# A change to a kernel

A Trainium2 kernel in raw Bass. Each change is traced through the code before it is run; then its result is given, and at the end why.

## The inputs

From the reference program:

~~~python
kernel_name = 'mk_decoder_postln_d1_seqx_r8_0944d7'
~~~

The reference program's inputs, by name, type and shape:

~~~text
x: float32 [4, 256, 256]
ctx_1024: float32 [4, 256, 128]
L0_attn_wq: float32 [256, 256]
L0_attn_bq: float32 [256]
L0_attn_wk: float32 [256, 256]
L0_attn_bk: float32 [256]
L0_attn_wv: float32 [256, 256]
L0_attn_bv: float32 [256]
L0_attn_wg: float32 [256, 256]
L0_attn_bg: float32 [256]
L0_attn_wo: float32 [256, 256]
L0_attn_bo: float32 [256]
L0_attn_gn_w: float32 [256]
L0_attn_gn_b: float32 [256]
L0_attn_gamma: float32 [16]
L0_xattn_in_proj_w: float32 [256, 128]
L0_xattn_conv_w: float32 [256, 4]
L0_xattn_conv_b: float32 [256]
L0_xattn_x_proj_w: float32 [40, 256]
L0_xattn_dt_proj_w: float32 [256, 8]
L0_xattn_dt_proj_b: float32 [256]
L0_xattn_A_log: float32 [256, 16]
L0_xattn_D: float32 [256]
L0_ffn_Wg: float32 [8, 256]
L0_ffn_W1: float32 [896, 256]
L0_ffn_W2: float32 [256, 896]
L0_ffn_W3: float32 [896, 256]
L0_ffn_A1: float32 [8, 32, 256]
L0_ffn_B1: float32 [8, 896, 32]
L0_ffn_A2: float32 [8, 32, 896]
L0_ffn_B2: float32 [8, 256, 32]
L0_ffn_A3: float32 [8, 32, 256]
L0_ffn_B3: float32 [8, 896, 32]
~~~

## The kernel

This version passes the check below. Parts that the changes do not touch are left out, as marked.

~~~python
import concourse.bass as bass
from concourse import mybir
from contextlib import ExitStack
B, S, H = 4, 256, 256
P = 128
NT, NH2 = S // P, H // P
HEADS, DH = 16, 16
GH = P // DH
DI, DS, DR, DC = 256, 16, 8, 4
E, R, F = 8, 32, 896
FM = F // P
EPS = 1e-5
NR = 2 * E + 2
UN = 2
UNITS = 2 * DS // UN
RING = 4
# ... lines 17 to 19 left out
for _n, _w in (("bq", 2), ("bk", 2), ("bg", 2), ("gnw", 2), ("gnb", 2), ("cw", 2 * DC), ("cb", 2),
               ("dtb", 2), ("D", 2), ("alog", 2 * DS)):
# ... lines 22 to 28 left out
    _at += _w
NFFW = _at
SPLIT = ("W1", "W3", "B1", "B3")
BLOCK = F // 2
BLOCKS = len(SPLIT) * 2 * F // BLOCK
PER_W = 2 * F // BLOCK
FF_PIECES = [("W1",), ("W3",), ("B3",), ("A1", "A3"), ("A2",), ("W2",), ("B2",)]
# ... lines 36 to 42 stand in the diff
    r1_ready=7, r1_pow=1, r1_shift=1, r2_shift=1, x1_ready=2, z_tanh=1, r2_ready=9, r2_pow=1, x2_ready=2, x2T_ready=2,
    lg_ready=1, lg_exp=1, rt_step=19,
    xf_filled=14, a_filled=2, rtT_ready=1, mk_ready=2, rw_ready=1, keep_ready=1, mk1_ready=1,
    xl_ready=1, am_ready=4, amh_ready=4, aml_ready=2, aml_pool=2,
    th_ready=14, s_ready=14, q3_ready=14, xs_ready=7, xsum_ready=7, xs_used=14,
    a2_ready=3, down_done=1, r3_ready=8, r3_pow=1, y_shift=1, y_ready=2,
# ... lines 49 to 59 stand in the diff
    uses = []
    for i in range(SLOTS):
        s, r = turn(i)
        if i == 11:
            uses += [("X2", 0)]
        if s < B and r % 2 == 0:
            uses += [("SC", PAIRS * s + 2 * r + w) for w in range(4)]
        if r == 0:
            uses += [("KN", s)] if s < B else []
            uses += [("GATE", s - 1)] if s <= B else []
            uses += [("OUT", s - 2)] if s > 1 else []
        if r == 1:
            uses += [("V", s)] if s < B else []
            uses += [("MEAN", s - 1)] if s <= B else []
        if r == 2:
            uses += [("VAR", s - 1)] if 0 < s <= B else []
            uses += [("Q", s + 1)] if 0 < s < B - 1 else []
        if r == 3:
            uses += [("KV", s)] if s < B else []
            uses += [("K", s + 1)] if s + 1 < B else []
        uses += {9: [("Z", 0)], 11: [("LG", 0), ("IN", 1)], 12: [("A1", 0), ("A3", 0)],
                 13: [("RT", 0), ("DBL", 1), ("MK", 0), ("MD", 0)], 15: [("DT", 1), ("RW", 0)]}.get(i, [])
    return uses
ROTATED = gen_order()
STAGED = [("OUT", B - 1)]
for _b in range(1, B):
    _n = [_b + 1] if _b + 1 < B else []
    STAGED += [("Z", _b)] + [("IN", n) for n in _n] + [("X2", _b), ("LG", _b)] + [("DBL", n) for n in _n] + [("A1", _b), ("RT", _b)]
    STAGED += [("DT", n) for n in _n] + [(name, _b) for name in ("MK", "MD", "A3", "RW")]
GEN = [(name, b) for name, b, _ in PRELUDE] + ROTATED + STAGED
SCORED = ROTATED.index(("SC", PAIRS * B - 1))
OWN_BANK = {("X2", 0): 5, ("A1", 0): 5, ("A3", 0): 2, ("VAR", B - 1): 0, ("RW", 0): 2}
LATE_BANK = {"VAR": 2, "KV": 3, "RT": 4, "DBL": 3, "MK": 0, "MD": 1, "GATE": 4, "OUT": 1, "MEAN": 0, "DT": 0}
LATE = [use for use in ROTATED[SCORED + 1:] if use not in OWN_BANK]
def bank_of(k, use):
    if use in OWN_BANK:
# ... lines 96 to 102 stand in the diff
EMPTIED = dict(IN=("conv_in", 3), Q=("q_ready", 2), K=("k_ready", 2), V=("v_ready", 4), DBL=("dbl_ready", 1),
               KN=("kd_ready", 1), DT=("dt_parts", 4), GATE=("gate_lin", 2), KV=("kv_ready", 1), MEAN=("gn_step", 6),
               VAR=("gn_step", 9), OUT=("r1_ready", 1), Z=("zT_ready", 1), X2=("xl_ready", 1), LG=("lg_ready", 1),
               A1=("am_ready", 3), A3=("am_ready", 4), RT=("rtT_ready", 1), MK=("mk_ready", 1), MD=("mk_ready", 2),
               RW=("rw_ready", 1))
def emptied(use):
    name, b = use
    if name == "SC":
# ... lines 111 to 113 left out
    earlier = [k for k in range(n) if GEN_AT[k] == at]
# ... lines 115 to 128 left out
def decoder_layer(nc, x, xT, ctxT, vec, rows, gammas, wattn, wssm, wdt, wroute, wff, wsp, out):
# ... lines 130 to 134 left out
    with ExitStack() as ctx:
# ... lines 136 to 139 left out
        bc_dram = nc.dram_tensor("bc_dram", (B, 2 * DS, S), f32, kind="Internal").ap()
# ... lines 141 to 145 left out
        wssm_sb = sb("wssm_sb", P, DI + 2 * (DR + 2 * DS))
# ... lines 147 to 166 left out
        nega = sb("nega", P, 2, DS)
        slots8 = sb("slots8", P, E)
        mhalf = sb("mhalf", P, 2)
# ... lines 170 to 177 left out
        dbl = sb("dbl", DR + 2 * DS, S)
        yT = sb("yT", P, 2, S)
        dt_w = sb("dt_w", P, 2, S)
        brow = sb("brow", P, 2, UN, S)
        crow = sb("crow", P, 2, UN, S)
        decay = sb("decay", P, 2, UN, S)
        ring = sb("ring", P, RING, UN, S)
# ... lines 185 to 192 left out
        x1 = sb("x1", P, B, NT, H)
        kT = sb("kT", P, 2, S)
        keysT = [kT[:], x1[:, B - 1]]
# ... lines 196 to 204 left out
        gst = sb("gst", P, 2, 6)
# ... lines 206 to 214 left out
        gshift = sb("gshift", P, 2)
# ... lines 216 to 247 left out
        spread_raw = x1[0:NR, B - 2:].rearrange("p b t h -> p (b t h)")[:, 0:5 * P]
# ... lines 249 to 261 left out
        st3, ve3, mv3, rs3, nm3 = st1, ve1, mv1, rs1, nm1
        yo = keep
        gen = [ps(f"gen{i}", P, 512) for i in range(2)]
        xf = [ps(f"xf{i}", P, 2, S) for i in range(2)]
        a2p = [ps(f"a2p{i}", P, 2, S) for i in range(2)]
        ret = ps("ret", P, 2, S)
# ... lines 268 to 274 stand in the diff
        for n in ("gen_filled", "w_vec", "w_rows", "w_gamma", "w_attn", "w_ssm", "w_dt", "w_route", "w_ff",
                  "pool_const", "dve_const", "act_const", "mask_step", "spread_const", "w_raw0", "w_raw1", "w_rawb", "act_high",
                  "w_low", "c_first0", "c_first1", "first_out"):
            sem[n] = ctx.enter_context(nc.semaphore(n))
        block = ctx.enter_context(nc.Block())
        def raw_block(w, c):
# ... lines 281 to 287 stand in the diff
        def du_of(b):
            return xpad[:, :, DC - 1:] if b == 0 else decay[:, 0]
        def tanh_of(b):
            return ring[:, 1] if b < 2 else vpad[:, 0]
        def log_of(b):
            return yT[:] if b < 2 else gth[:]
        def positive_of(b):
            return ring[:, 3] if b < 2 else vpad[:, 1]
        def zs_of(b):
            return x2[:] if b == 0 else q_sb[:]
        def gen_ready(eng, name, b):
            eng.wait_ge(sem["gen_filled"], FILLED[name, b])
            return gens[GEN_AT[FILLED[name, b] - 1]]
        def need(eng, name, b, n):
            value = b * PER[name] + n
            if value > 0:
# ... lines 304 to 317 stand in the diff
            return ap.rearrange("p (t n) -> p t n", n=n)
        def batches(eng, first, stage):
            first(0, 1)
            for b in range(1, B):
                stage(b, b - 1, b + 1 if b + 1 < B else None)
            stage(None, B - 1, None)
        @block.sync
        def _(sp):
# ... lines 326 to 329 left out
            def second_projection(w):
                if w == 3:
                    sp.wait_ge(sem["c_first0"], 16)
                    need(sp, "du_ready", 0, 1)
# ... lines 334 to 340 left out
            def spread(b):
# ... lines 342 to 344 left out
                for c in range(DS // UN):
                    need(sp, "drive_ready", b, max(2 * c - 2, 0))
                    sp.dma_start(brow[:, c % 2], of(bc_dram, b)[c * UN:(c + 1) * UN].partition_broadcast(P)
                                 ).then_inc(sem[f"b_in{c % 2}"], 16)
                    need_out(sp, b, max(2 * c - 2, 0))
                    sp.dma_start(crow[:, c % 2], of(bc_dram, b)[DS + c * UN:DS + (c + 1) * UN].partition_broadcast(P)
                                 ).then_inc(sem[f"c_in{c % 2}"], 16)
            def context(b):
                sp.wait_ge(sem["gen_filled"], FILLED["IN", b - 1])
# ... lines 354 to 368 left out
            for k, (s0, s1) in enumerate(((0, 2 * UN), (2 * UN, DS))):
                sp.dma_start(brow[:, k], of(bc_dram, 0)[k * UN:(k + 1) * UN].partition_broadcast(P)
                             ).then_inc(sem[f"b_in{k}"], 16)
                sp.dma_start(first_c[:, s0:s1], of(bc_dram, 0)[DS + s0:DS + s1].partition_broadcast(P)
                             ).then_inc(sem[f"c_first{k}"], 16)
# ... lines 374 to 392 left out
        def _(pool):
# ... lines 394 to 401 left out
            pool.memset(mhalf[:], -0.5).then_inc(pc, 1)
            pool.memset(decay[:], 0.0).then_inc(pc, 1)
# ... lines 404 to 424 left out
            def inputs(b):
                need(pool, "dt_step", b, 4)
                need(pool, "drive_ready", b, 0)
                pool.tensor_tensor(du_of(b), delta_of(b), u[:], ALU.mult).then_inc(sem["du_ready"], 1)
            def drive_unit(b, i):
                j, c = i % 2, i // 2
                if i == 0:
                    need(pool, "du_ready", b, 1)
                if j == 0:
                    need(pool, f"b_in{c % 2}", b, 16 * (c // 2 + 1))
                if i >= RING:
                    need(pool, "y_part", b, i - RING + 2)
                else:
                    need(pool, "y_part", b, 0)
                pool.tensor_tensor(ring[:, i % RING], du_of(b)[:, j].unsqueeze(1).broadcast_to([P, UN, S]),
                                   brow[:, c % 2], ALU.mult).then_inc(sem["drive_ready"], 1)
# ... lines 441 to 445 left out
            def decayed_queries(s):
# ... lines 447 to 449 left out
                else:
                    need(pool, "av_done", s - 1, 2)
                pool.tensor_tensor(qd[:], q_sb[:, :, P:], qdec[:], ALU.mult).then_inc(sem["qd_ready"], 1)
            def bias(s):
                if s == 0:
                    pool.wait_ge(sem["w_rows"], 16)
                need(pool, "xn_in", s, 16)
                pool.tensor_tensor(xb[:], xn_sb[:], bo_row.unsqueeze(1).broadcast_to([P, NT, H]), ALU.add
                                   ).then_inc(sem["xb_ready"], 1)
# ... lines 459 to 470 stand in the diff
                pool.tensor_tensor(x1[:, s], x1[:, s], gate[:], ALU.mult).then_inc(sem["ro_ready"], 1)
            def second_masks(b):
                need(pool, "am_ready", b, 4)
                mkT = mkTs[b % 2]
                for i in (2, 3):
                    need(pool, "amh_ready", b, i + 1)
# ... lines 477 to 479 left out
                pool.tensor_tensor(mkT[:, 1], mkT[:, 0], mkT[:, 1], ALU.add).then_inc(sem["mk1_ready"], 1)
            def first(b, nb):
                drive_unit(b, 0)
                drive_unit(b, 1)
                decayed_queries(0)
                bias(0)
                split_low(0, 0)
                split_low(0, 1)
                for i in range(SLOTS):
                    s, r = turn(i)
# ... lines 490 to 497 stand in the diff
                        root(s - 2, ve1, rs1, "r1_ready", 7, "r1_pow")
                    if r == 2 and 0 < s <= B:
                        root(s - 1, gvar, grs, "gn_step", 9, "gn_pow")
                    if r == 3 and 0 < s <= B:
                        gated(s - 1)
                    if r == 3 and 1 < s < B:
                        bias(s - 1)
# ... lines 505 to 513 left out
                    if i == 17:
                        bias(B - 1)
            def stage(b, fb, nb):
                for n, (m, k) in enumerate(MAIN):
# ... lines 518 to 521 left out
                    if b is not None:
                        for i in SCANS[n]:
                            if i + 2 < UNITS:
                                drive_unit(b, i + 2)
                    if k == 1:
# ... lines 527 to 531 left out
                        pool.tensor_tensor(xs[:, n % 4], fq[:, m % 2], ratioT[:], ALU.mult).then_inc(sem["xs_ready"], 1)
                        early = MAIN.index((m, 0))
                        need(pool, "xs_ready", fb, m + 1)
                        pool.tensor_tensor(xsums[m], xs[:, early % 4], xs[:, n % 4], ALU.add
# ... lines 536 to 549 left out
        def _(act):
            act.wait_ge(sem["w_vec"], 16)
            act.activation(nega[:], v_("alog").rearrange("p (j n) -> p j n", j=2), ACT.Exp).then_inc(sem["act_const"], 1)
            act.wait_ge(sem["dve_const"], 3)
            act.wait_ge(sem["pool_const"], 1)
            def decays(b, i):
                j, c = i % 2, i // 2
                if i == 0:
# ... lines 558 to 564 stand in the diff
                    need(act, *emptied(previous(1, GEN.index(("Z", 1)))))
# ... lines 566 to 576 stand in the diff
                                   ).then_inc(sem["decay_ready"], 1)
            def bank(b, name):
                return v3(gen_ready(act, name, b), S)
            def conv_input(b):
                g = bank(b, "IN")
                if b == 1:
                    need(act, "drive_ready", b, 0)
                act.activation(xpad[:, :, DC - 1:], g, ACT.Copy).then_inc(sem["conv_in"], 1)
                for j in range(2):
                    act.activation(cv[:, j], g[:, j], ACT.Identity, bias=cbh[:, j:j + 1],
                                   scale=cwh[:, j, DC - 1:DC]).then_inc(sem["conv_in"], 1)
# ... lines 588 to 591 left out
            def queries(s):
                g = bank(s, "Q")
                need(act, "qd_ready", s, 0)
                for t in range(2):
                    act.activation(q_sb[:, t], g[:, t], ACT.Identity, bias=v_("bq")[:, t:t + 1]).then_inc(sem["q_ready"], 1)
            def keys(s):
                g = bank(s, "K")
                for t in range(2):
                    act.activation(keysT[s % 2][:, t], g[:, t], ACT.Identity, bias=v_("bk")[:, t:t + 1]
                                   ).then_inc(sem["k_ready"], 1)
            def low_rank(b):
                g = bank(b, "DBL")
                need(act, "bc_out", b, 0)
                act.activation(dbl[:], g[0:DR + 2 * DS, 0], ACT.Copy).then_inc(sem["dbl_ready"], 1)
            def positive(b, g):
                for j in range(2):
                    act.activation(positive_of(b)[:, j], g[:, j], ACT.Relu, bias=v_("dtb")[:, j:j + 1]).then_inc(sem["dt_parts"], 1)
            def softplus_exp(b):
                g = bank(b, "DT")
                if b == 1:
                    need(act, "r2_ready", b - 1, 2)
                for j in range(2):
                    act.activation(log_of(b)[:, j], g[:, j], ACT.Abs, bias=v_("dtb")[:, j:j + 1]).then_inc(sem["dt_parts"], 1)
                positive(b, g)
                need(act, "dt_parts", b, 2)
                act.activation(tanh_of(b), log_of(b), ACT.Exp, scale=-1.0).then_inc(sem["dt_exp"], 1)
            def softplus_log(b):
                need(act, "dt_exp", b, 1)
                act.activation(log_of(b), tanh_of(b), ACT.Ln, bias=1.0).then_inc(sem["dt_log"], 1)
            def gate_tanh(s):
                g = bank(s, "GATE")
                need(act, "ro_ready", s, 0)
                for t in range(2):
                    act.activation(glin[:, t], g[:, t], ACT.Identity, bias=bgh[:, t:t + 1], scale=0.5
# ... lines 626 to 628 left out
            def start_y(b):
                if b > 0:
                    need(act, "r2_ready", b - 1, 2)
                for j in range(2):
                    act.activation(yT[:, j], u[:, j], ACT.Copy, scale=v_("D")[:, j:j + 1]).then_inc(sem["y_init"], 1)
            def z_columns(b):
                g = bank(b, "Z")
                need(act, "y_part", b, 1)
                act.activation(zT[:], g, ACT.Copy, scale=0.5).then_inc(sem["zT_ready"], 1)
            def attended(s):
                need(act, "r1_shift", s, 1)
                for t in range(NT):
                    act.activation(x1[:, s, t], xb[:, t], ACT.Identity, bias=nm1[:, t:t + 1], scale=rs1[:, t:t + 1]
# ... lines 642 to 645 left out
            def am_high(fb, which):
                for i in which:
# ... lines 648 to 650 left out
                    act.activation(am[:, 0, AM_ORDER[i]], am_full[:, AM_ORDER[i]], ACT.Copy).then_inc(sem["amh_ready"], 1)
            def masked(s, t):
                if s > 0:
                    act.wait_ge(sem["gen_filled"], FILLED["SC", PAIRS * (s - 1) + 4 * t + 3])
                need(act, "q_ready", s, t + 1)
                for a in range(2):
                    last = act.activation(qm[:, t, a], q_sb[:, t], ACT.Copy, scale=parity[:, a:a + 1])
                last.then_inc(sem["qm_ready"], 1)
            def split_high(w, c):
                if c == 0:
                    if w == 3:
                        act.wait_ge(sem["w_rawb"], 16 * PER_W)
                    else:
                        act.wait_ge(sem[f"w_raw{w % 2}"], 32 if w == 2 else 16)
                act.activation(wflat[:, 0, w, c * BLOCK:(c + 1) * BLOCK], raw_block(w, c), ACT.Copy
                               ).then_inc(sem["act_high"], 1)
            def drive_rows(b, c):
# ... lines 668 to 677 stand in the diff
                if b > 0:
                    need(act, "qd_ready", B, 0)
                act.activation(zs_of(b), x1[:, b], ACT.Tanh, scale=0.5).then_inc(sem["z_tanh"], 1)
            def first(b, nb):
                conv_input(b)
                conv_tanh(b)
                queries(0)
# ... lines 685 to 691 left out
                act.activation(spreadw[:].rearrange("q i p -> q (i p)"), spread_raw, ACT.Copy).then_inc(sem["spread_const"], 1)
                act.activation(le[:, 0, 0:2], mhalf[:], ACT.Exp).then_inc(sem["act_const"], 1)
# ... lines 694 to 702 left out
                for i in range(SLOTS):
# ... lines 704 to 706 left out
                    for unit in FIRST_UNITS.get(i, ()):
                        if 0 < unit < UNITS - 2:
                            decays(b, unit + 2)
                        if unit % 2 == 0 and unit // 2 + 2 < UNITS // 2:
                            drive_rows(b, unit // 2 + 2)
                    if r == 3 and 0 < s <= B:
                        norm_lin(s - 1)
# ... lines 714 to 719 stand in the diff
                    if r == 2 and s + 1 < B:
                        queries(s + 1)
                    if r == 3 and s + 1 < B:
                        masked(s + 1, 0)
                        keys(s + 1)
                    if i in HIGH_ACT:
                        split_high(*HIGH_ACT[i])
# ... lines 727 to 754 left out
            def normed(b):
                need(act, "r2_shift", b, 1)
                for t in range(NT):
                    act.activation(x2[:, t], r2[:, t], ACT.Identity, bias=nm[:, t:t + 1], scale=rs[:, t:t + 1]
                                   ).then_inc(sem["x2_ready"], 1)
            def turned(b):
                g = bank(b, "X2")
                act.activation(x2T[:], g, ACT.Copy).then_inc(sem["x2T_ready"], 1)
            def rounded(b):
                g = bank(b, "X2")
                act.activation(x2ss[b % 2][:, 0], g, ACT.Copy).then_inc(sem["x2T_ready"], 1)
# ... lines 766 to 768 left out
            def routed(b):
                g = gen_ready(act, "RT", b)
                act.activation(rtT[:], g[0:NR, 0:S], ACT.Copy).then_inc(sem["rtT_ready"], 1)
            def spread(b):
                if b == 0:
                    act.wait_ge(sem["w_low"], 2 * PER_W)
                for i, name in enumerate(("MK", "MD")):
                    act.activation(mkTs[b % 2][:, i], bank(b, name), ACT.Copy).then_inc(sem["mk_ready"], 1)
            def ratios(b):
                need(act, "xs_ready", b, 0)
                g = gen_ready(act, "RW", b)
                act.activation(ratioT[:], g[:, 0:S], ACT.Copy).then_inc(sem["rw_ready"], 1)
            def finished(fb):
                need(act, "y_shift", fb, 1)
                for t in range(NT):
                    act.activation(yo[:, t], r3[:, t], ACT.Identity, bias=nm3[:, t:t + 1], scale=rs3[:, t:t + 1]
# ... lines 785 to 787 left out
            def stage(b, fb, nb):
                for n in range(len(MAIN)):
# ... lines 790 to 793 left out
                    act.activation(fth[:, n % 2], xf[XF_BANK[n]][:, 0], ACT.Tanh, scale=0.5
                                   ).then_inc(sem["th_ready"], 1)
                    if b is not None:
                        for i in SCANS[n]:
                            if i + 2 < UNITS:
# ... lines 799 to 807 left out
                    if n == 4:
                        need(act, "r3_ready", fb, 0)
                        need(act, "y_out", fb, 0)
                        act.activation(keep[:], x2[:], ACT.Copy).then_inc(sem["keep_ready"], 1)
# ... lines 812 to 844 left out
        def _(pe):
# ... lines 846 to 856 left out
            def xf_free(fb, n):
                m, k = MAIN[n]
                if k == 1:
                    need(pe, "q3_ready", fb, MAIN.index((m, 0)) + 1)
                elif m >= 2:
                    need(pe, "q3_ready", fb, MAIN.index((m - 2, 1)) + 1)
# ... lines 863 to 873 left out
            def context(b):
                need(pe, "ctx_in", b, 16)
                g = v3(gen_use("IN", b), S)
# ... lines 877 to 879 left out
            def low_rank(b):
                g = v3(gen_use("DBL", b), S)
                need(pe, "u_ready", b, 1)
                for j in range(2):
                    last = mm(g[0:DR + 2 * DS, 0], w_xp[:, j], u[:, j], start=(j == 0), stop=(j == 1))
                last.then_inc(sem["gen_filled"], 1)
            def step_size(b):
                g = v3(gen_use("DT", b), S)
# ... lines 888 to 891 left out
            def token_values(s):
                g = v3(gen_use("V", s), H)
# ... lines 894 to 897 left out
            def token_keys(s):
                g = v3(gen_use("KN", s), H)
# ... lines 900 to 917 left out
            def start_y(b, fb):
                need(pe, "y_init", b, 2)
                if fb is not None:
                    need(pe, "am_ready", fb, 3)
                for j in range(2):
                    last = flip_add(slice(j * P, (j + 1) * P), yT[:, j], j == 0, False)
# ... lines 924 to 930 stand in the diff
                for s in range(UN):
                    last = flip_add(slice(j * P, (j + 1) * P), ring[:, i % RING, s], False, i >= UNITS - 2 and s == UN - 1)
                last.then_inc(sem["y_part"], 1)
            def base(fb, n):
                m, k = MAIN[n]
                xf_free(fb, n)
# ... lines 937 to 940 left out
                for half in range(2):
                    for t in range(2):
                        for i, (wp, xp) in enumerate(PARTS):
                            mm(xf[XF_BANK[n]][:, half], wsplit[:, wp, half, t, m * P:(m + 1) * P], x2ss[fb % 2][:, xp, t],
                               start=(half == 0 and t == 0 and i == 0), stop=False)
            def hidden(fb, n, based):
# ... lines 947 to 949 left out
                o = xf[XF_BANK[n]]
# ... lines 951 to 965 left out
            def shrink(fb, n):
                m, k = MAIN[n]
                if k == 0:
                    need(pe, "q3_ready", fb, n + 1)
                else:
                    need(pe, "xs_ready", fb, m + 1)
                if n == 0:
# ... lines 973 to 978 stand in the diff
                last.then_inc(sem["xs_used"], 1)
            def down(fb, m):
                need(pe, "xsum_ready", fb, m + 1)
                if m == 0:
                    if fb > 0:
                        need(pe, "r3_ready", fb - 1, 2)
                    else:
                        need(pe, "ro_lin", B - 1, 2)
                for t in range(NT):
                    mm(ret[:, t], xsums[m][:, t * P:(t + 1) * P], W2[:, m], start=(m == 0 and t == 0), stop=False)
# ... lines 989 to 994 left out
            def scores(s, t):
# ... lines 996 to 998 left out
                banks = [gen_use("SC", PAIRS * s + 4 * t + w) for w in range(4)]
                for chunk in range(2):
                    cs = slice(chunk * P, (chunk + 1) * P)
                    for w in range(4):
                        rows_ = slice(32 * w, 32 * w + 32)
                        done = mm(banks[w][:, chunk * S:(chunk + 1) * S].rearrange("p (a i) -> p a i", a=2),
                                  keysT[s % 2][rows_, t, cs], qm[rows_, t, :, cs], start=True, stop=True)
# ... lines 1006 to 1016 stand in the diff
                    for p_ in range(2):
                        for w in range(4):
                            last = mm(o[32 * w:32 * w + 32, t, cs],
                                      vpad[:, chunk, p_, t * P + 32 * w:t * P + 32 * w + 32], sc[:, w, 2 * chunk + p_],
                                      start=(t == 0 and chunk == 0 and p_ == 0), stop=(p_ == 1 and chunk == 0))
                if t == 1:
# ... lines 1023 to 1026 left out
                last.then_inc(sem["av_done"], 1)
# ... lines 1028 to 1034 left out
            def group_mean(s):
                g = gen_use("MEAN", s)
                need(pe, "gn_step", s, 5)
                mm(g[:, 0:4], headavg[:], gmv[:].rearrange("p t s -> p (t s)"), start=True, stop=True
                   ).then_inc(sem["gen_filled"], 1)
            def group_var(s):
                g = gen_use("VAR", s)
                need(pe, "gn_step", s, 8)
                mm(g[:, 0:2], headavg[:], gsq[:], start=True, stop=True).then_inc(sem["gen_filled"], 1)
            def attention_out(s):
                g = v3(gen_use("OUT", s), H)
                need(pe, "ro_ready", s, 1)
                for t in range(NT):
                    for k in range(2):
                        last = mm(g[:, t], x1[:, s, k, t * P:(t + 1) * P], wo[:, k], start=(k == 0), stop=(k == 1))
# ... lines 1050 to 1059 left out
            def first(b, nb):
# ... lines 1061 to 1063 left out
                project(0, "Q", wq)
                project(0, "K", wk)
# ... lines 1066 to 1072 left out
                project(1, "Q", wq)
                start_y(b, None)
                pe.wait_ge(sem["pool_const"], CONSTS)
                for i in range(SLOTS):
# ... lines 1077 to 1085 left out
                    for unit in FIRST_UNITS.get(i, ()):
                        if unit > 1:
                            add_states(b, unit - 2)
                    if i == 9:
                        add_states(b, UNITS - 2)
                        add_states(b, UNITS - 1)
# ... lines 1092 to 1102 left out
                    if r == 2 and 0 < s <= B:
                        group_var(s - 1)
                        if s + 1 < B:
                            project(s + 1, "Q", wq)
                    if r == 3 and s < B:
                        chunk_state(s)
                        if s + 1 < B:
                            project(s + 1, "K", wk)
# ... lines 1111 to 1150 left out
            def end_sum(fb):
                need(pe, "a2_ready", fb, 3)
                for t in range(NT):
                    for k in range(2):
                        last = mm(ret[:, t], a2m[:, 0, k, t * P:(t + 1) * P], B2[:, k], start=False, stop=(k == 1))
# ... lines 1156 to 1207 left out
        def _(dve):
            dc = sem["dve_const"]
            dve.wait_ge(sem["w_vec"], 16)
            dve.tensor_scalar(bgh[:], v_("bg"), 0.5, None, ALU.mult).then_inc(dc, 1)
            dve.tensor_scalar(cwh[:].rearrange("p j k -> p (j k)"), v_("cw"), 0.5, None, ALU.mult).then_inc(dc, 1)
            dve.tensor_scalar(cbh[:], v_("cb"), 0.5, None, ALU.mult).then_inc(dc, 1)
            dve.wait_ge(sem["act_const"], 1)
            dve.tensor_scalar(nega[:], nega[:], -1.0, None, ALU.mult).then_inc(dc, 1)
            dve.wait_ge(dc, 4)
            def masks(h0, h1):
                for h in range(h0, h1):
                    dve.tensor_tensor_scan(dmask[:, h], gamma_sb[:, h:h + 1].broadcast_to([P, P]), ident[:], 0.0,
                                           ALU.mult, ALU.add).then_inc(sem["mask_step"], 1)
            def bank(name, b, n):
                return v3(gen_ready(dve, name, b), n)
            def conv(b, i0=0, i1=2 * DC - 2):
                need(dve, "conv_in", b, 3)
                for k in range(DC - 1):
                    for j in range(2):
# ... lines 1227 to 1231 left out
                        dve.scalar_tensor_tensor(cv[:, j], xpad[:, j, k:k + S], cwh[:, j, k:k + 1], cv[:, j],
                                                 ALU.mult, ALU.add).then_inc(sem["conv_step"], 1)
            def conv_gate(b):
                need(dve, "conv_tanh", b, 1)
                dve.scalar_tensor_tensor(u[:], tanh_of(b), 1.0, cv[:], ALU.add, ALU.mult).then_inc(sem["u_ready"], 1)
            def token_values(s):
                g = bank("V", s, H)
                pairs = lambda ap: ap.rearrange("p (w a d) -> p w a d", a=2, d=DH)
                need(dve, "av_done", s, 0)
                for t in range(NT):
                    for p_ in range(2):
                        dve.tensor_tensor(pairs(vpad[:, t, p_])[:, :, p_], pairs(g[:, t])[:, :, p_],
                                          pairs(bv_row)[:, :, p_], ALU.add).then_inc(sem["v_ready"], 1)
            def token_keys(s):
                g = bank("KN", s, H)
                heads = lambda ap: ap.rearrange("p (h d) -> p h d", d=DH)
                dve.tensor_tensor(heads(kd), heads(g[:, 0]), dmask[:, :, P - 1:P].broadcast_to([P, HEADS, DH]), ALU.mult
                                  ).then_inc(sem["kd_ready"], 1)
            def step_small(b):
                d = delta_of(b)
                need(dve, "dt_exp", b, 1)
                dve.tensor_scalar(d, tanh_of(b), 1.0, -1.0, ALU.add, ALU.add).then_inc(sem["dt_step"], 1)
                need(dve, "dt_step", b, 1)
                dve.tensor_tensor(d, tanh_of(b), d, ALU.subtract).then_inc(sem["dt_step"], 1)
            def step_sum(b):
# ... lines 1257 to 1259 left out
                dve.tensor_tensor(d, d, log_of(b), ALU.add).then_inc(sem["dt_step"], 1)
                need(dve, "dt_step", b, 3)
                need(dve, "dt_parts", b, 4)
                dve.tensor_tensor(d, d, positive_of(b), ALU.add).then_inc(sem["dt_step"], 1)
            def chunk_state(s):
                g = bank("KV", s, P)
                need(dve, "av_done", s, 0)
                dve.tensor_tensor(kv[:], g[:, 0:2], headblk[:].unsqueeze(1).broadcast_to([P, 2, P]), ALU.mult
                                  ).then_inc(sem["kv_ready"], 1)
            def gate_silu(b):
                need(dve, "gate_tanh", b, 1)
                dve.scalar_tensor_tensor(gate[:], gth[:], 1.0, glin[:], ALU.add, ALU.mult).then_inc(sem["gate_ready"], 1)
            def scan(b, i):
                flat = lambda ap: ap.rearrange("p n t -> p (n t)")
                need(dve, "decay_ready", b, UN * (i + 1))
                need(dve, "drive_ready", b, i + 1)
                bank_ = flat(decay_of(b, i))
                dve.tensor_tensor_scan(bank_, bank_, flat(ring[:, i % RING]), 0.0, ALU.mult, ALU.add
                                       ).then_inc(sem["state_ready"], 1)
            def times_c(b, i):
                c = i // 2
                need(dve, f"c_in{c % 2}", b - 1, 16 * (c // 2 + 1))
                need(dve, "state_ready", b, i + 1)
                dve.tensor_tensor(ring[:, i % RING], decay_of(b, i), crow[:, c % 2], ALU.mult).then_inc(sem["out_dve"], 1)
            def decayed(s, i):
                g = gen_ready(dve, "SC", PAIRS * s + i)
                if i >= 4:
                    need(dve, "av_done", s, 1)
                else:
                    need(dve, "av_done", s, 0)
                dve.tensor_tensor(sc[:, i % 4].rearrange("p (c a) i -> p c a i", c=2),
                                  g.rearrange("p (c a i) -> p c a i", c=2, a=2),
                                  dmask[:, 2 * i:2 * i + 2].unsqueeze(1).broadcast_to([P, 2, 2, P]),
                                  ALU.mult).then_inc(sem["sc_ready"], 1)
            def masked_inputs(b, which):
# ... lines 1295 to 1297 left out
                for i in which:
# ... lines 1299 to 1302 left out
                    dve.tensor_tensor(am_full[:, slot], g, mkTs[b % 2][:, slot % 2], ALU.mult
# ... lines 1304 to 1310 left out
            def norm_stats(b, src, st_, mv_, ve_, ready, n):
                need(dve, ready, b, n)
                for t in range(NT):
                    dve.bn_stats(st_[:, t], src[:, t]).then_inc(sem[ready], 1)
                need(dve, ready, b, n + 2)
                dve.memset(ve_[:], EPS).then_inc(sem[ready], 1)
                for t in range(NT):
                    dve.bn_aggr(mv_[:, t], st_[:, t]).then_inc(sem[ready], 1)
                need(dve, ready, b, n + 5)
                dve.tensor_tensor(ve_[:], mv_[:, :, 1], ve_[:], ALU.add).then_inc(sem[ready], 1)
            def norm_shift(b, mv_, rs_, nm_, pow_, done):
# ... lines 1322 to 1338 stand in the diff
                masks(0, 8)
                conv(b)
                conv_gate(b)
                dve.wait_ge(sem["pool_const"], 10)
                dve.tensor_reduce(parity[:], headblk[:].rearrange("p (w a d) -> p a d w", a=2, d=DH)[:, :, 0], AX.X, ALU.add
                                  ).then_inc(dc, 1)
# ... lines 1345 to 1351 left out
                dve.tensor_tensor(du_of(b), delta_of(b), u[:], ALU.mult).then_inc(sem["du_ready"], 1)
                dve.wait_ge(sem["mask_step"], HEADS)
                token_keys(0)
                for t in range(2):
                    dve.tensor_tensor_scan(qdec[:, t], gamma_sb[:, HEADS + t:HEADS + t + 1].broadcast_to([P, P]),
                                           zero[:].broadcast_to([P, P]), 1.0, ALU.mult, ALU.add).then_inc(sem["mask_step"], 1)
                for i in range(SLOTS):
# ... lines 1359 to 1366 left out
                    for unit in units[:1]:
                        first_scan(b, unit)
                    if r == 3 and 0 < s <= B:
                        group_scale(s - 1)
                    if r == 1 and s > 1:
                        attended(s - 2)
# ... lines 1373 to 1381 stand in the diff
                        token_keys(s)
                    if r == 1:
                        if s < B:
                            token_values(s)
                        if s <= B:
                            group_mean(s - 1)
# ... lines 1388 to 1414 left out
                g = bank("X2", b, S)
                dve.tensor_tensor(x2ss[b % 2][:, 1], g, x2ss[b % 2][:, 0], ALU.subtract).then_inc(sem["xl_ready"], 1)
            def end_sum(fb):
                need(dve, "down_done", fb, 1)
                need(dve, "keep_ready", fb, 1)
                for t in range(NT):
# ... lines 1421 to 1429 stand in the diff
                    dve.bn_aggr(gmv[:, t], gst[:, t]).then_inc(sem["gn_step"], 1)
            def group_mean(s):
                g = gen_ready(dve, "MEAN", s)
                dve.tensor_tensor(gavg[:], g[:, 0:4].rearrange("p (t s) -> p t s", t=2), geps[:], ALU.add
                                  ).then_inc(sem["gn_step"], 1)
                need(dve, "gn_step", s, 6)
                dve.tensor_tensor(gdev[:], gmv[:, :, 0], gavg[:, :, 0], ALU.subtract).then_inc(sem["gn_step"], 1)
                need(dve, "gn_step", s, 7)
                dve.tensor_tensor(gsq[:], gdev[:], gdev[:], ALU.mult).then_inc(sem["gn_step"], 1)
            def group_var(s):
                g = gen_ready(dve, "VAR", s)
                dve.tensor_tensor(gvar[:], g[:, 0:2], gavg[:, :, 1], ALU.add).then_inc(sem["gn_step"], 1)
            def group_scale(s):
                need(dve, "gn_pow", s, 1)
                need(dve, "ro_lin", s, 0)
                dve.tensor_tensor(gscale[:], grs[:], v_("gnw"), ALU.mult).then_inc(sem["gn_step"], 1)
                need(dve, "gn_step", s, 10)
                dve.tensor_tensor(gms[:], gscale[:], gavg[:, :, 0], ALU.mult).then_inc(sem["gn_step"], 1)
                need(dve, "gn_step", s, 11)
                dve.tensor_tensor(gshift[:], v_("gnb"), gms[:], ALU.subtract).then_inc(sem["gn_step"], 1)
            def attended(s):
# ... lines 1451 to 1453 left out
                dve.tensor_tensor(xb[:], g, xb[:], ALU.add).then_inc(sem["r1_ready"], 1)
                norm_stats(s, xb, st1, mv1, ve1, "r1_ready", 1)
            def z_gate(b):
                need(dve, "z_tanh", b, 1)
                dve.scalar_tensor_tensor(zs_of(b), zs_of(b), 1.0, x1[:, b], ALU.add, ALU.mult).then_inc(sem["r2_ready"], 1)
            def crossed(b):
                need(dve, "y_part", b, UNITS + 1)
                need(dve, "zT_ready", b, 1)
                need(dve, "keep_ready", b, 0)
                dve.tensor_tensor(r2[:], acc[:], zT[:], ALU.mult).then_inc(sem["r2_ready"], 1)
                need(dve, "r2_ready", b, 2)
                dve.tensor_tensor(r2[:], r2[:], x1[:, b], ALU.add).then_inc(sem["r2_ready"], 1)
            def stage(b, fb, nb):
                if fb > 0:
                    end_sum(fb - 1)
                for n in range(len(MAIN)):
# ... lines 1470 to 1481 left out
                    for i in units[:1]:
                        scan(b, i)
                        times_c(b, i)
                    o = xf[XF_BANK[n]]
                    need(dve, "th_ready", fb, n + 1)
                    dve.scalar_tensor_tensor(fs[:, n % 2], fth[:, n % 2], 1.0, o[:, 0], ALU.add, ALU.mult
# ... lines 1488 to 1497 left out
                    dve.tensor_tensor(product, fs[:, n % 2], o[:, 1], ALU.mult).then_inc(sem["q3_ready"], 1)
                    for i in units[1:]:
                        scan(b, i)
# ... lines 1501 to 1527 left out
                dve.tensor_tensor(a2m[:, 0], a2m[:, 0], a2m[:, 1], ALU.add).then_inc(sem["a2_ready"], 1)
# ... lines 1529 to 1535 left out
            def second_input(fb, k):
                need(dve, "xs_used", fb, len(MAIN) - 1 + k)
                need(dve, "mk1_ready", fb, 1)
                dve.tensor_tensor(a2m[:, k], a2p[k][:], mkTs[fb % 2][:, k], ALU.mult).then_inc(sem["a2_ready"], 1)
            def route(b, part_):
# ... lines 1541 to 1545 left out
                wide = lambda ap: ap.unsqueeze(2).broadcast_to([P, NT, E])
                slots = slots8[:].unsqueeze(1).broadcast_to([P, NT, E])
                if part_ == 0:
# ... lines 1549 to 1552 left out
                    did(dve.scalar_tensor_tensor(eq[:], lg[:], 0.0, slots, ALU.is_equal, ALU.mult))
                    did(dve.tensor_reduce(t1[:], eq[:], AX.X, ALU.max))
                    did(dve.tensor_tensor(mk0, eq[:], wide(t1[:]), ALU.is_equal))
                if part_ == 1:
                    need(dve, "lg_exp", b, 1)
                    did(dve.tensor_reduce(top[:, :, 0], le[:], AX.X, ALU.max))
                    did(dve.scalar_tensor_tensor(pr[:], mk0, -4.0, le[:], ALU.mult, ALU.add))
                    did(dve.tensor_reduce(top[:, :, 1], pr[:], AX.X, ALU.max))
                    did(dve.tensor_tensor(eq[:], pr[:], wide(top[:, :, 1]), ALU.is_equal))
                    did(dve.tensor_tensor(eq[:], eq[:], slots, ALU.mult))
# ... lines 1563 to 1566 left out
                    did(dve.tensor_tensor(ratio[:], top[:, :, 1], t2[:], ALU.mult))
                    did(dve.tensor_copy(ratio_high.bitcast(f32r), ratio[:]))
                    did(dve.tensor_tensor(ratio_low, ratio[:], ratio_high, ALU.subtract))
                if part_ == 2:
                    did(dve.tensor_tensor(t1[:], top[:, :, 0], top[:, :, 1], ALU.add))
                    did(dve.reciprocal(t2[:], t1[:]))
                    did(dve.scalar_tensor_tensor(share[:], top[:, :, 0], 0.5, t2[:], ALU.mult, ALU.mult))
# ... lines 1574 to 1611 left out
~~~

## The check

Each version is built for the chip and then run in the instruction-level simulator with its race detector on. The run must end, and the outputs must be finite and agree with the reference within bounds. A version can fail by a data race, a semaphore race, a deadlock, NaN or inf, wrong values, a read of memory that it has not written, or a refusal by the build. The simulator fills memory that was never written with NaN and refuses most reads of bytes that still belong to an earlier tile.

## Change 1, to the kernel above

~~~diff
--- before.py
+++ after.py
@@ -36,7 +36,7 @@
 PER = dict(
     x_in0=16, x_in1=16, xn_in=16, ctx_in=16, bc_out=16, b_in0=64, b_in1=64, c_in0=64, c_in1=64, y_out=16,
     conv_in=3, conv_step=6, conv_tanh=1, u_ready=1, dbl_ready=1, dt_parts=4, dt_exp=1, dt_log=1, dt_step=4,
-    du_ready=1, decay_ready=2 * DS, drive_ready=UNITS, state_ready=UNITS, out_ready=UNITS, out_dve=UNITS,
+    du_ready=1, decay_ready=2 * DS, drive_ready=UNITS, state_ready=UNITS, out_dve=UNITS, av_copy=2,
     y_init=2, y_part=UNITS + 1, zT_ready=1,
     q_ready=2, qm_ready=2, qd_ready=1, k_ready=2, gate_lin=2, gate_tanh=1, gate_ready=1, v_ready=4, kd_ready=1,
     kv_ready=1, sc_ready=8, av_done=2, gn_step=12, gn_pow=1, ro_lin=2, ro_ready=1, xb_ready=1,
@@ -49,11 +49,10 @@
 )
 GIVEN = ("xs_used", "xsum_ready", "r3_ready", "a2_ready", "xs_ready", "s_ready", "q3_ready", "y_out")
 PAIRS = HEADS // 2
-PRELUDE = [("IN", 0, 0), ("Q", 0, 1), ("K", 0, 2), ("DBL", 0, 3), ("DT", 0, 4), ("V", 0, 0), ("KN", 0, 1),
-           ("SC", 0, 2), ("SC", 1, 3), ("SC", 2, 4), ("SC", 3, 0), ("Q", 1, 1)]
+PRELUDE = [("IN", 0, 0), ("Q", 0, 1), ("K", 0, 2), ("DBL", 0, 3), ("DT", 0, 0), ("V", 0, 2), ("KN", 0, 1),
+           ("SC", 0, 3), ("SC", 1, 0), ("SC", 2, 2), ("SC", 3, 1), ("Q", 1, 3)]
 SLOTS = 18
 FIRST_UNITS = {0: (0,), 1: (1, 2), 2: (3, 4), 3: (5, 6), 4: (7,), 5: (8, 9), 6: (10, 11), 7: (12, 13), 8: (14, 15)}
-FIRST_DVE = (4, 9, 15)
 def turn(i):
     return (i + 2) // 4, (i + 2) % 4
 def gen_order():
@@ -96,7 +95,7 @@
         return OWN_BANK[use]
     if use in LATE:
         return LATE_BANK[use[0]]
-    return (2, 3, 4, 0, 1)[[u for u in ROTATED[:k + 1] if u not in OWN_BANK].index(use) % 5]
+    return (0, 2, 1, 3)[[u for u in ROTATED[:k + 1] if u not in OWN_BANK].index(use) % 4]
 GEN_AT = [at for _, _, at in PRELUDE] + [bank_of(k, use) for k, use in enumerate(ROTATED)]
 GEN_AT += [{"X2": 1, "DBL": 1, "DT": 1, "A1": 5, "A3": 1}.get(name, 0) for name, _ in STAGED]
 FILLED = {use: n + 1 for n, use in enumerate(GEN)}
@@ -268,7 +267,7 @@
         acc = ps("acc", P, 2, S)
         flat2 = lambda t: t[:].rearrange("p t s -> p (t s)")
         gens = [gen[0][:], gen[1][:], flat2(a2p[0]), flat2(xf[0]), flat2(xf[1]), flat2(acc)]
-        rets = [a2p[1], ret]
+        att = a2p[1]
         first_c = am[:].bitcast(f32).rearrange("p a k n t -> p (a k n) t")
         wflat = wsplit[:].rearrange("p q w t f -> p q w (t f)")
         sem = {n: ctx.enter_context(nc.semaphore(n)) for n in PER}
@@ -281,7 +280,7 @@
             return b3_raw[c][:, 0:BLOCK] if w == 3 else raw[w % 2][:, c * BLOCK:(c + 1) * BLOCK]
         def decay_of(b, i):
             if b == 0:
-                return decay[:, i % 2]
+                return xf[1][:] if i % 2 == 0 else ret[:]
             return v3(gens[1], S) if i % 2 == 0 else ret[:]
         def delta_of(b):
             return dt_w[:] if b % 2 == 0 else decay[:, 1]
@@ -304,14 +303,6 @@
                 eng.wait_ge(sem[name], value + (name in GIVEN))
         def need_out(eng, b, units):
             need(eng, "out_dve", b - 1, units)
-        def first_turn(i):
-            return [k for k in range(UNITS) if (k in FIRST_DVE) == (i in FIRST_DVE)].index(i)
-        def first_c_read(eng, i):
-            mine = [k for k in range(UNITS) if (k in FIRST_DVE) == (i in FIRST_DVE)]
-            if i == mine[0]:
-                eng.wait_ge(sem["c_first0"], 16)
-            if i == [k for k in mine if k >= 4][0]:
-                eng.wait_ge(sem["c_first1"], 16)
         def of(ap, b):
             return ap[b]
         def v3(ap, n):
@@ -459,12 +450,6 @@
             def root(b, src, dst, ready, n, done):
                 need(pool, ready, b, n)
                 pool.tensor_tensor(dst[:], src[:], mhalf[:], ALU.pow).then_inc(sem[done], 1)
-            def first_times_c(b, i):
-                j, c = i % 2, i // 2
-                first_c_read(pool, i)
-                need(pool, "state_ready", b, i + 1)
-                unit = ring[:, i % RING]
-                pool.tensor_tensor(unit, unit, first_c[:, c * UN:(c + 1) * UN], ALU.mult).then_inc(sem["out_ready"], 1)
             def gated(s):
                 need(pool, "ro_lin", s, 2)
                 need(pool, "gate_ready", s, 1)
@@ -490,8 +475,6 @@
                     for unit in FIRST_UNITS.get(i, ()):
                         if unit + 2 < UNITS:
                             drive_unit(b, unit + 2)
-                        if unit not in FIRST_DVE:
-                            first_times_c(b, unit)
                     if r == 1 and 0 < s < B:
                         decayed_queries(s)
                     if r == 1 and s > 1:
@@ -558,7 +541,8 @@
                     need(act, "dt_step", b, 4)
                 to = decay_of(b, i)
                 if b == 0:
-                    need(act, "state_ready", b, max(i - 1, 0))
+                    if i >= 2:
+                        act.wait_ge(sem["first_out"], i - 1)
                 elif i >= 2:
                     need(act, "out_dve", b - 1, i - 1)
                 elif i == 0 and b == 1:
@@ -566,11 +550,10 @@
                 elif i == 0:
                     need(act, "am_ready", b - 1, 4)
                 elif b == 1:
-                    need(act, "ro_lin", B - 1, 2)
+                    act.wait_ge(sem["first_out"], UNITS)
                 else:
                     need(act, "r3_ready", b - 2, 2)
-                if b > 0:
-                    act.activation(to[:, :, 0:1], mhalf[:].unsqueeze(2), ACT.Copy, scale=0.0)
+                act.activation(to[:, :, 0:1], mhalf[:].unsqueeze(2), ACT.Copy, scale=0.0)
                 for n in range(UN):
                     s_ = c * UN + n
                     act.activation(to[:, n, 1:], delta_of(b)[:, j, 1:], ACT.Exp, scale=nega[:, j, s_:s_ + 1]
@@ -668,10 +651,15 @@
                 need(act, "drive_ready", b, 2 * c - 2)
                 act.dma_start(brow[:, c % 2], of(bc_dram, b)[c * UN:(c + 1) * UN].partition_broadcast(P)
                               ).then_inc(sem[f"b_in{c % 2}"], 16)
+            def attention_copy(s):
+                need(act, "av_done", s, 2)
+                for t in range(2):
+                    act.activation(x1[:, s, t], att[:, t], ACT.Copy).then_inc(sem["av_copy"], 1)
             def norm_lin(s):
                 need(act, "gn_step", s, 12)
+                need(act, "av_copy", s, 2)
                 for t in range(2):
-                    act.activation(x1[:, s, t], rets[s % 2][:, t], ACT.Identity, bias=gshift[:, t:t + 1],
+                    act.activation(x1[:, s, t], x1[:, s, t], ACT.Identity, bias=gshift[:, t:t + 1],
                                    scale=gscale[:, t:t + 1]).then_inc(sem["ro_lin"], 1)
             def z_input(b):
                 need(act, "x1_ready", b, 2)
@@ -714,6 +702,7 @@
                     if r == 0 and 0 < s < B:
                         masked(s, 1)
                     if r == 0 and 0 < s <= B:
+                        attention_copy(s - 1)
                         gate_tanh(s - 1)
                     if r == 2 and s > 1:
                         attended(s - 2)
@@ -924,7 +913,7 @@
                 last.then_inc(sem["y_part"], 1)
             def add_states(b, i):
                 if b == 0:
-                    pe.wait_ge(sem["first_out" if i in FIRST_DVE else "out_ready"], first_turn(i) + 1)
+                    pe.wait_ge(sem["first_out"], i + 1)
                 else:
                     need_out(pe, b, i + 1)
                 j = i % 2
@@ -973,6 +962,7 @@
                     need(pe, "am_ready", fb, 4)
                     if fb == 0:
                         need(pe, "rw_ready", fb, 1)
+                        need(pe, "av_copy", B - 1, 2)
                 for t in range(2):
                     last = mm(a2p[k][:, t], A2[:, m, t * P:(t + 1) * P], xs[:, n % 4], start=(m == 0 and t == 0),
                               stop=(m == FM - 1))
@@ -1006,11 +996,11 @@
                         if chunk == 1:
                             done.then_inc(sem["gen_filled"], 1)
             def values(s, t):
-                o = rets[s % 2]
+                o = att
                 need(pe, "sc_ready", s, 4 * t + 4)
                 if t == 0:
-                    if s > 1:
-                        need(pe, "ro_lin", s - 2, 2)
+                    if s > 0:
+                        need(pe, "av_copy", s - 1, 2)
                     need(pe, "v_ready", s, 4)
                 for chunk in range(2):
                     cs = slice(chunk * P, (chunk + 1) * P)
@@ -1322,17 +1312,13 @@
                 need(dve, pow_, b, 1)
                 dve.scalar_tensor_tensor(nm_[:], mv_[:, :, 0], -1.0, rs_[:], ALU.mult, ALU.mult).then_inc(sem[done], 1)
             def first_scan(b, i):
-                flat = lambda ap: ap.rearrange("p n t -> p (n t)")
-                need(dve, "decay_ready", b, UN * (i + 1))
-                need(dve, "drive_ready", b, i + 1)
-                unit = ring[:, i % RING]
-                dve.tensor_tensor_scan(flat(unit), flat(decay[:, i % 2]), flat(unit), 0.0,
-                                       ALU.mult, ALU.add).then_inc(sem["state_ready"], 1)
-                if i in FIRST_DVE:
-                    c = i // 2
-                    first_c_read(dve, i)
-                    need(dve, "state_ready", b, i + 1)
-                    dve.tensor_tensor(unit, unit, first_c[:, c * UN:(c + 1) * UN], ALU.mult).then_inc(sem["first_out"], 1)
+                scan(b, i)
+                c = i // 2
+                if c in (0, 2) and i % 2 == 0:
+                    dve.wait_ge(sem[f"c_first{c // 2}"], 16)
+                need(dve, "state_ready", b, i + 1)
+                dve.tensor_tensor(ring[:, i % RING], decay_of(b, i), first_c[:, c * UN:(c + 1) * UN], ALU.mult
+                                  ).then_inc(sem["first_out"], 1)
             def first(b, nb):
                 dve.wait_ge(sem["w_gamma"], 16)
                 dve.wait_ge(sem["pool_const"], 4)
@@ -1373,9 +1359,9 @@
                     if i == 0:
                         for k in range(4):
                             decayed(0, k)
-                    if s < B:
-                        decayed(s, 2 * r)
-                        decayed(s, 2 * r + 1)
+                    if s < B and r % 2 == 0:
+                        for k in range(4):
+                            decayed(s, 2 * r + k)
                     for unit in units[1:]:
                         first_scan(b, unit)
                     if r == 0 and s < B:
@@ -1421,9 +1407,9 @@
                     dve.scalar_tensor_tensor(r3[:, t], ret[:, t], share[:, t:t + 1], keep[:, t], ALU.mult, ALU.add
                                              ).then_inc(sem["r3_ready"], 1)
             def group_stats(s):
-                need(dve, "av_done", s, 2)
+                need(dve, "av_copy", s, 2)
                 for t in range(2):
-                    dve.bn_stats(gst[:, t], rets[s % 2][:, t]).then_inc(sem["gn_step"], 1)
+                    dve.bn_stats(gst[:, t], x1[:, s, t]).then_inc(sem["gn_step"], 1)
                 need(dve, "gn_step", s, 2)
                 dve.memset(geps[:, :, 1], EPS).then_inc(sem["gn_step"], 1)
                 for t in range(2):
~~~

### Trace

1. The hunks in order.
- `PER`: drops `out_ready`, adds `av_copy=2`.
- `PRELUDE`: DT to bank 0, V to 2, SC0..3 to 3, 0, 2, 1, Q1 to 3. `FIRST_DVE` goes.
- `bank_of`: rotation (0,2,1,3); bank 4 (`xf[1]`) leaves the rotation.
- `rets` becomes `att = a2p[1]`.
- `decay_of(0,i)`: `xf[1]` for even i, `ret` for odd i.
- `first_turn` and `first_c_read` go.
- Pool loses `first_times_c` and its calls.
- ACT `decays`: waits on `first_out`, zero column always written.
- ACT adds `attention_copy`; `norm_lin` works in place on `x1[:, s]`; the call stands at r == 0.
- PE: `add_states` waits `first_out`; `shrink` waits `av_copy`; `values` writes `att` behind `av_copy`.
- DVE: `first_scan` runs scan and product for all units; `decayed` comes four at a time on even r; `group_stats` reads `x1`.

2. Are decay bytes complete? For b = 0, ACT now writes column 0 with `ACT.Copy, scale=0.0` from `mhalf`, then columns 1.. by `ACT.Exp`. Each unit's two exponentials raise `decay_ready`, and `scan` waits UN*(i+1): 2, 4, ..., 32. Column 0 precedes the increments on ACT, and the Trainium skill's PSUM page calls that engine's queue strict FIFO. `mhalf` comes from Pool. Decay 0 waits `dt_step` 4 from DVE, whose program passes `dve.wait_ge(sem["pool_const"], 10)`; the `mhalf` memset stands early among the constants, but its exact number is left out. Its value is -0.5, finite, so the product is zero. This closes apart from that unseen number.

3. Buffer reuse of decay: unit i overwrites unit i-2. ACT waits `first_out` at i-1. i=2 waits 1 (unit 0 multiplied), i=8 waits 7 (units 0..6), i=15 waits 14 (units 0..13). DVE increments in order after the product, the last reader. No ACT write meets a DVE read in that bank. The old `state_ready` wait named the same units, so the schedule moves only by the product, on the same DVE queue. Closed by `act.wait_ge(sem["first_out"], i - 1)`.

4. Operands: each view is [P,2,256] fp32, 2 KiB, one bank. `scan` reads one PSUM input and one SBUF ring and writes fp32 PSUM. The product reads one PSUM input, and `first_c` in SBUF. A VectorE instruction may take one PSUM tensor, so both are legal. The same shape serves b >= 1.

5. `first_c`: unit 0 has c = 0 and waits `c_first0`; unit 4 has c = 2 and waits `c_first1`. Columns c*2 below 4 belong to the first DMA, from 4 on to the second. All readers are on DVE in order. `am` aliases these bytes; DVE writes `am_full` later itself, and `am_high` follows `am_ready`. Closes.

6. Ring: `drive_unit(i)` waits `y_part` i-2, meaning units to i-4 added. `add_states(i)` waits `first_out` i+1: 1, ..., 16. Sixteen increments exist. The product overwrites the drive only after `state_ready` i+1. Closes.

7. Does anyone use `xf[1]` or `ret` too early? Bank 4 has no prelude or rotated use now. `LATE_BANK` begins after SC31 in slot 12: RT in slot 13, then GATE. PE passes `add_states(b, 15)` in slot 9 with `first_out` at 16, so DVE is finished with both banks. `down` writes `ret` later on PE, with start=True first. For b = 1, `decays(1,1)` writes `ret` after `first_out` UNITS. Even units use `gens[1]` behind `emptied(previous(...))`. No conflict.

8. Prelude reuse. Bank 0: IN, DT, SC1; bank 2: K, V, SC2; bank 1: Q0, KN, SC3; bank 3: DBL, SC0, Q1. DT waits `conv_in` 3, V waits `k_ready` 2, SC1 waits `dt_parts` 4, SC2 waits `v_ready` 4, SC3 waits `kd_ready`. Q1 waits the SC0 reader, `decayed(0,0)` in DVE slot 0. Can that block? DVE reaches it after `first_scan(0)`, which needs decay 0 and drive 0; drives 0..3 need no `y_part`. PE's `start_y`, behind `project(1,"Q")`, is not needed there. SC7 lands in bank 3 behind Q1 and needs ACT `queries(1)` in slot 0; its earlier `decays(2)` needs only unit 0. No cycle in printed lines.

9. Rotation: slot 0 SC4..7 take 0,2,1,3; slot 1 KV0, K1 take 0,2; slot 2 SC8..11 take 1,3,0,2, then KN 1, GATE0 3; slot 3 V 0, MEAN0 2; slot 4 SC12..15 take 1,3,0,2, VAR0 1, Q2 3. VAR0 needs `decayed(1,4)` of slot 4 to have emptied bank 1. If DVE read VAR ahead of `decayed` it would block, but the `group_var` call on DVE is left out. Middle: slot 8 SC take 2,1,3,0, VAR 2, Q 1. Last: slot 12 SC take 2,1,3,0, after MEAN 1, LG 3, IN1 0 of slot 11. Emptying counts follow use names, not banks, so the semaphores stay matched.

10. `decayed`: slot 0 does 0..3 then 4..7; slot 2 (s=1, r=0) does 0..3; slot 4 does 4..7; slot 12 is the last with s=3. Every index occurs once. `sc[:, i%4]` is reused behind `av_done` s,1 and the next s behind `av_done` s,0. `values(s,0)` wants `sc_ready` 4, `values(s,1)` 8; both arrive no later than before. Closes.

11. Attention: `values(s)` fills `att`; `attention_copy(s)` waits `av_done` 2 and raises `av_copy` by 2. `values(1)` waits 2, `values(3)` waits 6, `shrink` waits 8 before `a2p[1]`. One bank therefore suffices. `group_stats` reads `x1[:, s]` after `av_copy`; `norm_lin` overwrites it after `gn_step` 12, following all statistics.

12. Is x1[:, s] free when copied? `x1[:, 3]` is `keysT[1]`, used for s=1 and 3. `attention_copy(3)` waits `av_done` 8, behind `scores(3)` on PE. `spread_raw` spans `x1[:, 2:]`; ACT reads it before the loop and copies s=2 in slot 10. Any other aliases of `x1` are left out. Closes on printed lines.

13. New cycle risk: in slot 2 ACT does decays 5 and 6 before `attention_copy(0)`; they need units 3 and 4 from DVE slot 2. If `group_stats(0)` stood before those units on DVE, both would wait for ever. Its call is left out. The printed order needs it only before `group_mean(s-1)` at r == 1, so a place after the units is available.

14. Weighing: no printed line shows a fault. The riskiest new access is the ACT rewrite of `xf[1]`/`ret` against the DVE product, closed by the `first_out` wait. The remaining doubt is a deadlock through the unprinted positions of the DVE group calls. The forecast is a pass.

Verdict before the run: it passes the check (chance of passing: 77 in 100).

### Result

The version passed the check.

## Why change 1 passed

A near version failed with a data race:

~~~text
PsumBankConflict: PSUM bank conflict (core 0): Activation READ(a2p1) and the earlier DVE READ(a2p1) both use PSUM bank 5, partitions 0-31, and nothing orders them: the earlier instruction is DVE instruction #66 and engine Activation is only synchronized with DVE instructions through #63.
Prior Instruction I-4135 : DVE BNStats out=[dt.float32@gst_set+6:[[12, 128], [1, 6]]] in=[dt.float32@a2p1_set+256:[[512, 128], [1, 256]]]  update:S[gn_step]++1
Current Instruction I-812 : ACT Activation wait:S[av_done]>=2 out=[dt.float32@x1_set:[[2048, 128], [1, 256]]] in=[dt.float32@a2p1_set:[[512, 128], [1, 256]], 0, 1, 0] func=ActivationFunctionType.Copy  update:S[av_copy]++1
~~~

From that version to this one:

~~~diff
--- before.py
+++ after.py
@@ -964,5 +964,4 @@
                         need(pe, "rw_ready", fb, 1)
                         need(pe, "av_copy", B - 1, 2)
-                        need(pe, "gn_step", B - 1, 2)
                 for t in range(2):
                     last = mm(a2p[k][:, t], A2[:, m, t * P:(t + 1) * P], xs[:, n % 4], start=(m == 0 and t == 0),
@@ -1003,5 +1002,4 @@
                     if s > 0:
                         need(pe, "av_copy", s - 1, 2)
-                        need(pe, "gn_step", s - 1, 2)
                     need(pe, "v_ready", s, 4)
                 for chunk in range(2):
@@ -1410,7 +1408,7 @@
                                              ).then_inc(sem["r3_ready"], 1)
             def group_stats(s):
-                need(dve, "av_done", s, 2)
+                need(dve, "av_copy", s, 2)
                 for t in range(2):
-                    dve.bn_stats(gst[:, t], att[:, t]).then_inc(sem["gn_step"], 1)
+                    dve.bn_stats(gst[:, t], x1[:, s, t]).then_inc(sem["gn_step"], 1)
                 need(dve, "gn_step", s, 2)
                 dve.memset(geps[:, :, 1], EPS).then_inc(sem["gn_step"], 1)
~~~

The place most easily broken is `att = a2p[1]`, now the single attention bank. After `values(s, t)` fills it, ACT copies it in `attention_copy(s)` behind `need(act, "av_done", s, 2)`.

In the near version `group_stats` also read `att` behind that same wait. Its `dve.bn_stats` on `a2p1_set+256` and ACT's Copy from `a2p1_set` were therefore siblings, with nothing between them. The message names both reads: bank 5, partitions 0-31, ACT synchronized with DVE only through #63 while the read was #66. The columns differ, but the bank is the same.

Here `need(dve, "av_copy", s, 2)` precedes `bn_stats(gst[:, t], x1[:, s, t])`. DVE's statistics no longer touch the bank, and they read SBUF after both copies. `norm_lin` overwrites `x1[:, s]` only after `gn_step` 12. PE refills the bank only after `av_copy` of the previous `s`.

The deciding rule, from the message and the Trainium skill's PSUM page, is that two different engines must be ordered on one bank and quadrant, even for two reads. In the kernel before the change ACT's `norm_lin` read `rets[s % 2]` after `gn_step` 12, which ordered it behind the DVE reads.

On a chip. No chip run of this version is shown, and a pass in the simulator leaves that open.

The trace in hindsight. The forecast was right. Step 11 decided it: statistics read `x1[:, s]` after `av_copy`, and `att` is refilled only after the copy. Step 14 ranked `xf[1]`/`ret` as riskier.

Step 9 is false in two places. "slot 8 SC take 2,1,3,0, VAR 2, Q 1" should be 3,0,2,1, then VAR 3, Q 0. "slot 12 SC take 2,1,3,0, after MEAN 1, LG 3, IN1 0" should be 3,0,2,1 after MEAN 0, LG 2, IN1 1.

Steps 2, 9, 12 and 13 leaned on left-out lines: the `mhalf` count, the DVE group calls, any other `x1` aliases. The pass settles the feared deadlock in the simulator.

To carry over. When a copy out of a PSUM bank is added on one engine, list every other engine that still reads that bank behind the same producer wait; order those reads or move them to the copy, because two reads of one bank and quadrant by different engines also collide.
